# A change to a kernel

A Trainium2 kernel in raw Bass. Each change is traced through the code before it is run; then its result is given, and at the end why.

## The inputs

The reference program's inputs, by name, type and shape:

~~~text
x: float32 [32, 128, 256]
ctx_1024: float32 [32, 128, 256]
g_xattn: float32 [1]
g_ffn: float32 [1]
L0_xattn_wq_w: float32 [256, 256]
L0_xattn_wq_b: float32 [256]
L0_xattn_wk_w: float32 [256, 256]
L0_xattn_wk_b: float32 [256]
L0_xattn_wv_w: float32 [256, 256]
L0_xattn_wv_b: float32 [256]
L0_xattn_dense_w: float32 [256, 256]
L0_xattn_dense_b: float32 [256]
L0_ffn_router_w: float32 [256, 14]
L0_ffn_w1: float32 [14, 256, 512]
L0_ffn_b1: float32 [14, 512]
L0_ffn_w2: float32 [14, 512, 256]
L0_ffn_b2: float32 [14, 256]
~~~

## The kernel

This version passes the check below. Parts that the changes do not touch are left out, as marked.

~~~python
from contextlib import ExitStack
import numpy as np
import concourse.bass as bass
from concourse import mybir
P = 128
B = 32
D = 256
DC = D // P
H = 16
DH = D // H
HQ = 4
QUADS = H // HQ
RT = 32
HT = RT // DH
VB = 32
HG = H // DC
E = 14
F = 512
FC = F // P
TOK = B * P
REGION = TOK + P
HALF = P // 2
MIXED = E
FULL = (TOK // HALF - 1 - MIXED + 1) // 2
SLOTS = FULL + MIXED
R = 5
RING = [0, 1, 2, 0, 1]
EARLY = 2 * R
EARLY_BATCHES = 24
IDLE_ROWS = 13 * P
ROW = D + 2
MEAN = D
RSTD = D + 1
NEG = -1.0e9
EPS = 1e-5
NO_TOKEN = TOK
NAMES = E * REGION + IDLE_ROWS
RANK = D
COUNT = RANK + 32
LINES = COUNT + 16
WIDE = D + E
XLOGIT = D + 16
ROUND = 1.5 * 2.0 ** 23
HEAD_OF = [ch * HG + HT * q + v for q in range(QUADS) for ch in range(DC) for v in range(HT)]
B1_AT = DC * F
B2_AT = B1_AT + FC
UPW = B2_AT + D
# ... lines 48 to 51 left out
ALU = mybir.AluOpType
ACT = mybir.ActivationFunctionType
AX_X = mybir.AxisListType.X
CONST_COLS = {}
FIRST_CONSTS = P + HT
# ... lines 57 to 78 left out
    def __init__(self, i, k):
        self.i, self.k = i, k
        self.n = i * 4 + k
        self.slot = k % 4
        self.par = k % 2
        self.round = i + k // 4
        self.static = isinstance(i, int)
    def ok(self, last=B - 1):
        return not self.static or 0 <= self.n <= last
    def back(self, k):
        return Batch(self.i, self.k - k)
def wait(eng, sem, value):
    if isinstance(value, int) and value <= 0:
        return
    eng.wait_ge(sem, value)
def run_steps(eng, step):
    for t in range(12):
        step(Batch(0, t))
    with eng.Fori(3, B // 4 - 1) as i:
        for j in range(4):
            step(Batch(i, j))
    for t in range(B - 4, B + 2):
        step(Batch(t // 4, t % 4))
def transfers(s, mixed):
    return sum(1 if u < FULL else mixed for u in range(s % R, s + 1, R))
def batch(n):
    return Batch(0, n)
def flamingo_kernel(nc, x, ctxt, gates, wq, wk, wv, wd, wd_turned, bqk, bv, bd, bd_column, rw, w1b, b1, w2, consts, out):
    token_rows = nc.dram_tensor("token_rows", [TOK + P, ROW], F32, kind="Internal").ap()
    token_names = nc.dram_tensor("token_names", [NAMES, 2], I32, kind="Internal").ap()
    x_view = x.rearrange("b s d -> s b d")
    out_rows = out.rearrange("b s d -> (b s) d")
    with ExitStack() as ctx:
        def sb(name, shape, dt=F32):
            return ctx.enter_context(nc.sbuf_tensor(name, shape, dt))
        def sem(name):
            return ctx.enter_context(nc.semaphore(name))
        w_ring = sb("w_ring", [P, R, UPW])
        W2 = sb("W2", [P, E, FC, D])
        C = sb("C", [P, consts.shape[1]])
        def const(name):
            a, b = CONST_COLS[name]
            return C[:, a:b]
# ... lines 122 to 161 left out
        ARENA = 17000
        arena = sb("arena", [P, ARENA])
        taken = [0]
        def part(n):
            taken[0] += n
            assert taken[0] <= ARENA, taken
            return arena[:, taken[0] - n:taken[0]]
# ... lines 169 to 231 left out
        bank = [ctx.enter_context(nc.psum_tensor(f"bank{k}", [P, 512], F32)) for k in range(8)]
# ... lines 233 to 283 left out
        probs_ready = sem("probs_ready")
# ... lines 285 to 317 left out
        counts_done = sem("counts_done")
        table_step = sem("table_step")
        slot_columns = sem("slot_columns")
        slot_lines = sem("slot_lines")
        scalar_waits = sem("scalar_waits")
        tables_ready = sem("tables_ready")
        rows_fetched = [sem(f"rows_fetched{r}") for r in range(R)]
        fetch_named = sem("fetch_named")
# ... lines 326 to 343 left out
        def _(sp):
            def hold(sem_, value):
                wait(sp, sem_, value)
                if not isinstance(value, int):
                    sp.sem_inc(load_waits, 1)
            def load_x(b):
                hold(x_used, b.n - 3)
                hold(xn_ready, b.n - 3)
                sp.dma_start(x_in[:, b.slot, :], x_view[:, bass.ds(b.n, 1), :]
                             .rearrange("s b d -> s (b d)")).then_inc(x_loaded[b.slot], 16)
            def load_c(b):
                hold(v_done, b.n - 3)
                sp.dma_start(c_in[:, b.slot, :, :].rearrange("p c s -> p (c s)"),
                             ctxt[:, bass.ds(b.n, 1), :].rearrange("p b n -> p (b n)")
                             ).then_inc(c_loaded[b.slot], 16)
            def store(b):
                hold(rstd2_ready, b.n + 1)
                sp.dma_start(token_rows[bass.ds(b.n * P, P), :], rows[:, b.slot, :]).then_inc(row_stored[b.slot], 16)
            def load_names(r, s):
                row = sp.value_load(slot_rows[0:1, bass.ds(s, 1)], min_val=0, max_val=NAMES - P)
                sp.dma_start(slot_names[:, bass.ds(s, 1), :].rearrange("p s o -> p (s o)"), token_names[bass.ds(row, P), :]
                             ).then_inc(names_loaded[r], 16)
            def load_half_names(r, s):
                j = s - FULL
                for at, where in ((0, half_rows), (HALF, fixed_rows)):
                    row = sp.value_load(where[0:1, j:j + 1], min_val=0, max_val=NAMES - HALF)
                    sp.dma_start(slot_names[at:at + HALF, s, :], token_names[bass.ds(row, HALF), :]
                                 ).then_inc(names_loaded[r], 16)
            def load_resident(e, behind=0):
                hold(base_ready, behind)
                sp.dma_start(W1[:, e, :], w1b[e, :, 0:DC * F]).then_inc(resident_loaded[e], 16)
            def load_up(r, s):
                ex = sp.value_load(slot_expert[0:1, bass.ds(s, 1)], min_val=0, max_val=E - 1)
                sp.dma_start(w_ring[:, r, :], w1b[bass.ds(ex, 1), :, :].rearrange("e p n -> (e p) n")
                             ).then_inc(up_loaded[r], 16)
# ... lines 379 to 399 left out
            def next_up(s):
                hold(hid_t_ready, s - R + 1)
                hold(base_ready, s - R + 1)
                load_up(s % R, s)
            for r in range(4):
                hold(name_stored[r], 16 * (EARLY_BATCHES // 4) + 16)
            hold(tables_ready, 1)
            load_names(0, 0)
            load_names(1, 1)
# ... lines 409 to 437 left out
            for r in range(4):
                hold(name_stored[r], 16 * (B // 4) + 16)
            hold(tables_ready, 2)
            for s in range(EARLY, FULL):
                if s == EARLY + 2:
# ... lines 443 to 447 left out
            load_resident(7, 16)
            hold(tables_ready, 3)
            for s in range(FULL, SLOTS):
                hold(names_loaded[s % R], 16 * transfers(s - R, 2))
# ... lines 452 to 465 left out
            def blank_out():
                pool.memset(idle_row, 0.0).then_inc(setup_pool, 1)
                pool.memset(no_names, NO_TOKEN).then_inc(setup_pool, 1)
            def write_blanks():
                pool.wait_ge(setup_pool, 2)
                pool.dma_start(token_rows[TOK:TOK + P, :], idle_row).then_inc(idle_written, 16)
                blank = token_names.rearrange("(p n) o -> p (n o)", p=P)
                for r in range(4):
                    n = slice(r * NAMES // P // 2, (r + 1) * NAMES // P // 2)
                    pool.dma_start(blank[:, n], no_names[:, n]).then_inc(name_stored[r], 16)
            def hold(sem_, value):
                wait(pool, sem_, value)
                if not isinstance(value, int):
                    pool.sem_inc(pool_waits, 1)
            def guarded(var, safe, counter):
                pool.tensor_scalar(safe, var, EPS, None, ALU.add).then_inc(counter, 1)
            def inverse_std(b, safe, at, counter, done_):
                hold(counter, b.n + 1)
                pool.tensor_tensor(at, safe, half[:, :], ALU.pow).then_inc(done_, 1)
            def guarded_rows(h):
                hold(moments2_ready, h.n + 1)
                guarded(rows[:, h.slot, RSTD:ROW], guarded2[:, h.slot, :], rstd2_step)
            def inverse_rows(h):
                inverse_std(h, guarded2[:, h.slot, :], rows[:, h.slot, RSTD:ROW], rstd2_step, rstd2_ready)
            def scatter_name(b):
                pool.indirect_dma_start(
                    out=token_names, out_offset=bass.IndirectOffsetOnAxis(ap=pos[:, b.slot:b.slot + 1], axis=0),
                    in_=name[:, b.slot, :], in_offset=None).then_inc(name_stored[b.slot], 16)
# ... lines 494 to 511 left out
            def store(r, s):
                hold(idx_ready, s + 1)
                hold(out_ready, s + 1)
                pool.indirect_dma_start(
                    out=out_rows, out_offset=bass.IndirectOffsetOnAxis(ap=g_name[:, r, 0:1], axis=0),
                    in_=g_out[:, r, :], in_offset=None, bounds_check=TOK - 1, oob_is_err=False
                ).then_inc(out_stored[r], 16)
            early_rows = token_rows[0:EARLY_BATCHES * P, :]
            def fetch_behind(s):
                hold(base_ready, s + 1)
                fetch(s % R, s + R)
# ... lines 523 to 530 left out
            def row_scale(h):
                guarded_rows(h)
                inverse_rows(h)
# ... lines 534 to 541 left out
            def centre(h):
                pool.tensor_scalar(from_mean[:, 1, :], rw_sum[:, :], rows[:, h.slot, MEAN:RSTD], None,
                                   ALU.mult).then_inc(centre_ready, 1)
# ... lines 545 to 617 left out
            def names(g):
                name_pair(g)
                scatter_name(g.back(1))
                scatter_name(g)
            def refetch(s):
                hold(base_ready, s - R + 1)
                fetch(s % R, s, early_rows)
# ... lines 625 to 657 left out
        def _(act):
# ... lines 659 to 667 left out
            def hold(sem_, value):
                wait(act, sem_, value)
                if not isinstance(value, int):
                    act.sem_inc(scalar_waits, 1)
            def load_up(r, s):
                ex = act.value_load(slot_expert[0:1, bass.ds(s, 1)], min_val=0, max_val=E - 1)
                act.dma_start(w_ring[:, r, :], w1b[bass.ds(ex, 1), :, :].rearrange("e p n -> (e p) n")
                              ).then_inc(up_loaded[r], 16)
            def load_half(r, s):
                j = s - FULL
                ex = act.value_load(half_expert[0:1, j:j + 1], min_val=0, max_val=E - 1)
                weights = w1b[bass.ds(ex, 1), :, :].rearrange("e p n -> (e p) n")
                act.dma_start(w_ring[:, r, 0:B2_AT], weights[:, 0:B2_AT]).then_inc(up_loaded[r], 16)
                act.dma_start(w_ring[0:HALF, r, B2_AT:UPW], weights[0:HALF, B2_AT:UPW]).then_inc(up_loaded[r], 16)
                act.dma_start(w_ring[HALF:P, r, B2_AT:UPW], w1b[j, HALF:P, B2_AT:UPW]).then_inc(up_loaded[r], 16)
            def gelu(k, s):
                act.wait_ge(up_loaded[k], 16 * transfers(s, 3))
                act.wait_ge(hid_done, s + 1)
                for ch in range(FC):
                    ins = act.activation(hid_t[:, RING[k], ch, :], hid_bank[k][:, ch * P:(ch + 1) * P], ACT.Gelu,
                                         bias=w_ring[:, k, B1_AT + ch:B1_AT + ch + 1])
                ins.then_inc(hid_t_ready, 1)
            def expert_in(s):
# ... lines 691 to 695 left out
                else:
                    if s + R == FULL:
                        act.wait_ge(tables_ready, 3)
                        act.wait_ge(b1_loaded, 16)
                    load_half(s % R, s + R)
# ... lines 701 to 710 left out
            def half_in(s):
                half_gelu(s)
                if s + R < SLOTS:
                    hold(hid_t_ready, s + 1)
                    hold(base_ready, s + 1)
                    load_half(s % R, s + R)
# ... lines 717 to 724 left out
            def transposed_probs(n, q):
                act.wait_ge(probs_transposed, n.n * 4 + (q + 1))
                wait(act, av_done, n.n)
                act.activation(probs_t[:, q, :, :].rearrange("p v s -> p (v s)"),
                               bank[4 + q % 2][:, :], ACT.Copy).then_inc(probs_t_scalar, 1)
            def transposed_rows(a):
                act.wait_ge(xh_transposed, a.n + 1)
                wait(act, q_done, a.n - 3)
                wait(act, dense_done, a.n - 3)
                act.activation(xh_t[:, a.back(2).slot, :, :].rearrange("p c s -> p (c s)"),
                               bank[6][:, 0:D], ACT.Copy).then_inc(xh_ready, 1)
# ... lines 736 to 752 left out
            def exp_of_logits(e):
                act.wait_ge(shifted_ready, e.n + 1)
                act.activation(exp_logits[:, :, :], shifted[:, :, :], ACT.Exp).then_inc(exp_logits_ready, 2)
# ... lines 756 to 760 left out
                    spread_values(b)
                if a.ok():
                    transposed_rows(a)
                    biased_keys(a)
                if f.ok() and f.par == 1:
                    exp_of_logits(f)
                if b.ok():
                    for q in range(QUADS):
                        exponentials(b, q)
                if b.ok():
                    transposed_probs(b, 2)
            run_steps(act, step)
            last = batch(B - 1)
            transposed_probs(batch(30), 3)
            spread_values(last)
            for q in range(QUADS):
                exponentials(last, q)
            transposed_probs(last, 2)
            transposed_probs(last, 3)
            exp_of_logits(batch(29))
            for k in range(4):
                gelu(k, k)
            exp_of_logits(last)
            gelu(4, 4)
            act.wait_ge(tables_ready, 2)
            for s in range(R, FULL):
                expert_in(s)
            for s in range(FULL, SLOTS):
                half_in(s)
        @block.vector
        def _(dve):
            def cast_constants():
                dve.wait_ge(consts_loaded, 16)
                dve.tensor_copy(rows_of_bf[:, :, :].rearrange("p g q -> p (g q)"), const("rows_of"))
                dve.tensor_copy(later_bf[:, :, :], const("later").rearrange("p (o k) -> p o k", o=1)
                                .to_broadcast([P, HQ, RT]))
                dve.tensor_copy(before_bf[:, :], const("before")).then_inc(consts_cast, 1)
                dve.wait_ge(small_loaded, 48)
                dve.wait_ge(tanh_done, 1)
                dve.tensor_scalar(bd_spread, bd_cols.rearrange("p (c o) -> p c o", o=1).to_broadcast([P, DC, P]),
                                  gate[:, 0:1], None, ALU.mult)
                dve.tensor_copy(bv_rep, bv_sb.rearrange("p (c o) -> p c o", o=1).to_broadcast([P, DC, P])
                                ).then_inc(bv_spread, 1)
            def fold_gate():
                dve.wait_ge(out_bias_done, 1)
                dve.tensor_tensor(resid_bias, bank[5][:, 0:D], bd_rep, ALU.add).then_inc(bv_spread, 1)
                dve.wait_ge(bv_spread, 2)
                dve.tensor_scalar(resid_bias, resid_bias, gate[:, 0:1], None, ALU.mult).then_inc(resid_bias_ready, 1)
                dve.tensor_scalar(wd_sb[:, :, 0:D], wd_sb[:, :, 0:D], gate[:, 0:1], None, ALU.mult).then_inc(wd_scaled, 1)
            def widen_router():
                dve.wait_ge(router_folded, 1)
                dve.tensor_scalar(wd_sb[:, :, D:WIDE], bank[7][:, 0:2 * E].rearrange("p (c e) -> p c e", c=DC),
                                  gate[:, 0:1], None, ALU.mult)
                dve.tensor_copy(rw_sum[:, :], bank[7][:, 32:32 + E]).then_inc(router_wide, 1)
            def keep_router_bias():
                dve.wait_ge(router_bias_done, 1)
                dve.tensor_copy(rw_bias[:, :], bank[7][:, 48:48 + E]).then_inc(router_ready, 1)
            done = [0]
            def link(ins):
                done[0] += 1
                ins.then_inc(table_step, 1)
                dve.wait_ge(table_step, done[0])
            index = const("token")[:, 0:1]
            def place(key_base, size):
                link(dve.tensor_tensor_scan(t_cum, t_one, t_tiles, 0.0, ALU.mult, ALU.add))
                link(dve.scalar_tensor_tensor(t_key, t_cum, float(-size), key_base, ALU.mult, ALU.add))
                link(dve.tensor_scalar(t_past, t_cum, index, None, ALU.is_le))
                link(dve.tensor_tensor(t_at[:, 1:E + 1], t_key, t_past, ALU.mult))
                dve.tensor_reduce(t_e, t_past, axis=AX_X, op=ALU.add)
                link(dve.tensor_reduce(t_c, t_at, axis=AX_X, op=ALU.max))
                link(dve.tensor_scalar(t_row, index, float(size), t_c, ALU.mult, ALU.add))
                dve.tensor_scalar(t_e, t_e, float(E - 1), None, ALU.min).then_inc(slot_columns, 1)
            def early_tiles(stage):
                if stage > 1:
                    dve.wait_ge(table_step, stage - 1)
                if stage == 1:
                    ins = dve.tensor_scalar(t_tiles, bank[5][:, COUNT:COUNT + E], (1 - P) / 2.0, 1.0 / P,
                                            ALU.add, ALU.mult)
                if stage == 2:
                    ins = dve.tensor_scalar(t_tiles, t_tiles, ROUND, -ROUND, ALU.add, ALU.add)
                if stage == 3:
                    ins = dve.tensor_tensor_scan(t_cum, t_one, t_tiles, 0.0, ALU.mult, ALU.add)
                if stage == 4:
                    dve.tensor_scalar(t_past, t_cum, index, None, ALU.is_le)
                    ins = dve.scalar_tensor_tensor(t_key, t_cum, float(-P), const("next_region"), ALU.mult, ALU.add)
                if stage == 5:
                    ins = dve.tensor_tensor(t_at[:, 1:E + 1], t_key, t_past, ALU.mult)
                if stage == 6:
                    dve.tensor_reduce(t_e, t_past, axis=AX_X, op=ALU.add)
                    ins = dve.tensor_reduce(t_c, t_at, axis=AX_X, op=ALU.max)
                if stage == 7:
                    dve.tensor_scalar(t_row, index, float(P), t_c, ALU.mult, ALU.add)
                    ins = dve.tensor_scalar(t_e, t_e, float(E - 1), None, ALU.min)
                ins.then_inc(table_step, 1)
                if stage == 7:
                    dve.sem_inc(slot_columns, 1)
                done[0] = stage
            def take_early():
                dve.tensor_scalar(t_high, t_cum, float(EARLY), None, ALU.min)
                link(dve.tensor_tensor(t_low, t_cum, t_tiles, ALU.subtract))
                link(dve.tensor_scalar(t_low, t_low, float(EARLY), None, ALU.min))
                link(dve.tensor_tensor(t_taken[:, 0:E], t_high, t_low, ALU.subtract))
                dve.tensor_scalar(t_round, t_taken[:, 0:E], ROUND, None, ALU.add)
                dve.tensor_scalar(t_at[:, 0:1], t_taken[:, 0:1], float(P), None, ALU.mult)
                dve.scalar_tensor_tensor(t_key_base, t_taken[:, 1:E + 1], float(P), const("next_region"), ALU.mult, ALU.add)
            def remaining_tiles():
                dve.wait_ge(counts_done, 1)
                link(dve.scalar_tensor_tensor(t_left, t_taken[:, 0:E], float(-P), bank[7][:, 0:E], ALU.mult, ALU.add))
                link(dve.tensor_scalar(t_left, t_left, (HALF - 1) / 2.0, 1.0 / HALF, ALU.add, ALU.mult))
                link(dve.tensor_scalar(t_left, t_left, ROUND, -(ROUND + 1), ALU.add, ALU.add))
                link(dve.tensor_scalar(t_halves, t_left, 0.0, None, ALU.max))
                link(dve.tensor_scalar(t_tiles, t_halves, 0.5, -0.25, ALU.mult, ALU.add))
                link(dve.tensor_scalar(t_tiles, t_tiles, ROUND, -ROUND, ALU.add, ALU.add))
            def take_full():
                dve.wait_ge(slot_lines, 1)
                dve.tensor_scalar(t_high, t_cum, float(FULL - EARLY), None, ALU.min)
                dve.scalar_tensor_tensor(t_fixed, t_taken[:, 0:E], float(P), const("region"), ALU.mult, ALU.add)
                link(dve.tensor_tensor(t_low, t_cum, t_tiles, ALU.subtract))
                link(dve.tensor_scalar(t_low, t_low, float(FULL - EARLY), None, ALU.min))
                link(dve.scalar_tensor_tensor(t_fixed, t_halves, float(HALF), t_fixed, ALU.mult, ALU.add))
                link(dve.tensor_tensor(t_taken[:, 0:E], t_high, t_low, ALU.subtract))
            def half_tiles():
                dve.scalar_tensor_tensor(t_key_base, t_taken[:, 1:E + 1], float(P), t_key_base, ALU.mult, ALU.add)
                dve.scalar_tensor_tensor(t_at[:, 0:1], t_taken[:, 0:1], float(P), t_at[:, 0:1], ALU.mult, ALU.add)
                link(dve.scalar_tensor_tensor(t_tiles, t_taken[:, 0:E], -2.0, t_halves, ALU.mult, ALU.add))
            def table_lines(first, n):
                if first:
                    dve.wait_ge(slot_lines, 1)
                dve.tensor_copy(slot_table[0:1, :, first:first + n],
                                bank[5][0:1, LINES:LINES + 2 * n].rearrange("p (k s) -> p k s", k=2)
                                ).then_inc(tables_ready, 1)
            def half_lines():
                dve.wait_ge(slot_lines, 2)
                dve.tensor_copy(half_table[0:1, 2, :], t_fixed[0:1, :])
                dve.tensor_copy(half_table[0:1, 0:2, :],
                                bank[5][0:1, LINES:LINES + 2 * MIXED].rearrange("p (k s) -> p k s", k=2)
                                ).then_inc(tables_ready, 1)
            def up(r, s, at=bank[3]):
                dve.wait_ge(gx_transposed, s + 1)
                dve.tensor_copy(g_xt[:, RING[r], :, :].rearrange("p c s -> p (c s)"), at[:, 0:D]).then_inc(gx_ready, 1)
            def norm(r, s):
                dve.wait_ge(rows_fetched[r], s // R * 16 + 16)
                wait(dve, gx_transposed, s - 1)
                dve.tensor_scalar(g_xn[:, RING[r], :], g_rows[:, r, 0:D], g_rows[:, r, MEAN:RSTD], g_rows[:, r, RSTD:ROW],
                                  ALU.subtract, ALU.mult).then_inc(gx_normed, 1)
            def start_out(r, s):
                wait(dve, out_stored[r], s // R * 16)
                dve.tensor_copy(g_name[:, r, :], slot_names[:, bass.ds(s, 1), :].rearrange("p s o -> p (s o)")
                                ).then_inc(idx_ready, 1)
                dve.wait_ge(up_loaded[r], 16 * transfers(s, 3))
                dve.wait_ge(idx_ready, s + 1)
                dve.scalar_tensor_tensor(g_out[:, r, :], w_ring[:, r, B2_AT:B2_AT + D], g_name[:, r, 1:2].bitcast(F32),
                                         g_rows[:, r, 0:D], ALU.mult, ALU.add).then_inc(base_ready, 1)
            def result(r, s):
                dve.wait_ge(base_ready, s + 1)
                dve.wait_ge(y_done, s + 1)
                dve.scalar_tensor_tensor(g_out[:, r, :], y_bank[r][:, 0:D], g_name[:, r, 1:2].bitcast(F32),
                                         g_out[:, r, :], ALU.mult, ALU.add).then_inc(out_ready, 1)
            def hidden(s):
                j = s - FULL
                dve.wait_ge(half_hid_done, j + 1)
                wait(dve, hid_turned, j - 1)
                dve.tensor_copy(u_sb[:, s % 2, :], bank[5][:, :]).then_inc(hidden_ready, 1)
            def full_slot(s):
                start_out((s + 1) % R, s + 1)
                up((s + 2) % R, s + 2)
                norm((s + 3) % R, s + 3)
                if s == FULL - 2:
                    hidden(FULL)
                    up((s + 3) % R, s + 3)
                result(s % R, s)
            def mixed_slot(s):
                if s + 3 < SLOTS:
                    norm((s + 3) % R, s + 3)
                if s + 1 < SLOTS:
                    start_out((s + 1) % R, s + 1)
                if s + 2 < SLOTS:
                    hidden(s + 2)
                if s + 3 < SLOTS:
                    up((s + 3) % R, s + 3)
                result(s % R, s)
            def maxima(b, q):
                dve.wait_ge(scores_ready, b.n + 1)
                dve.tensor_reduce(negmax[:, b.par, q * HQ:(q + 1) * HQ],
                                  bank[q][:, :].rearrange("p (v k) -> p v k", v=HQ),
                                  axis=AX_X, op=ALU.max, negate=True).then_inc(max_ready, 1)
            def transposed_probs(b, q):
                dve.wait_ge(probs_transposed, b.n * 4 + (q + 1))
                wait(dve, av_done, b.n)
                dve.tensor_copy(probs_t[:, q, :, :].rearrange("p v s -> p (v s)"),
                                bank[4 + q % 2][:, :]).then_inc(probs_t_vector, 1)
            def normed(n):
                dve.wait_ge(rstd_ready, n.n + 1)
                dve.tensor_scalar(xn[:, n.par, :], x_in[:, n.slot, :], moments[:, n.slot, 0:1], rstd[:, n.slot, 1:2],
                                  ALU.subtract, ALU.mult).then_inc(xn_ready, 1)
            def reciprocals():
                dve.tensor_copy(rinv_t, bank[5][:, 0:D]).then_inc(rinv_t_ready, 1)
            def normalise(c):
                dve.wait_ge(rinv_t_ready, c.n + 1)
                dve.wait_ge(av_done, c.n + 1)
                wait(dve, dense_done, c.n)
                dve.tensor_tensor(attn_t, bank[7][:, 0:D], rinv_t, ALU.mult).then_inc(attn_ready, 1)
            def residual(c, at=bank[0]):
                dve.wait_ge(dense_done, c.n + 1)
                dve.wait_ge(given_ready, c.n + 1)
                dve.scalar_tensor_tensor(scaled[:, :], at[:, XLOGIT:XLOGIT + E], rstd[:, c.slot, 2:3],
                                         given[:, c.slot, :], ALU.mult, ALU.add).then_inc(logits_scaled, 1)
                dve.wait_ge(x_used, c.n + 1)
                wait(dve, row_stored[c.slot], c.round * 16)
                dve.tensor_tensor(rows[:, c.slot, 0:D], at[:, 0:D], x_biased[:, c.slot, :],
                                  ALU.add).then_inc(x2_ready, 1)
                wait(dve, logits_ready, c.n - 3)
                dve.wait_ge(logits_scaled, c.n + 1)
                dve.tensor_tensor(summed[:, c.slot, :], at[:, D:WIDE], scaled[:, :], ALU.add).then_inc(logits_summed, 1)
            def finish_logits(h):
                dve.wait_ge(logits_ready, h.n)
                dve.wait_ge(logits_summed, h.n + 1)
                dve.scalar_tensor_tensor(centred[:, :], rw_sum[:, :], rows[:, h.slot, MEAN:RSTD],
                                         summed[:, h.slot, :], ALU.mult, ALU.subtract).then_inc(logits_centred, 1)
                dve.wait_ge(rstd2_ready, h.n + 1)
                dve.wait_ge(logits_centred, h.n + 1)
                dve.tensor_scalar(logits[:, h.slot, :], centred[:, :], rows[:, h.slot, RSTD:ROW], -1.0,
                                  ALU.mult, ALU.mult).then_inc(logits_ready, 1)
            def reciprocal(b):
                dve.wait_ge(probs_ready, b.n * H + H)
                wait(dve, rinv_rep_ready, b.n)
                dve.reciprocal(rinv[:, :], rsum[:, b.par, :]).then_inc(rinv_ready, 1)
            def rank_copy(f):
                dve.wait_ge(onehot_ready, f.n + 1)
                return dve.tensor_tensor(rank_at[:, :, :],
                                        bank[5][:, RANK:RANK + 2 * E].rearrange("p (r e) -> p r e", r=2),
                                        const("region").rearrange("p (o e) -> p o e", o=1)
                                        .to_broadcast([P, 2, E]), ALU.add)
            def close_route(f, mixed):
                base = (f.n - 1) * 4
                dve.wait_ge(exp_logits_ready, f.n + 1)
                dve.tensor_reduce(exp_sum[:, :], exp_logits[:, :, :], axis=AX_X,
                                  op=ALU.add).then_inc(route_step, 1)
                dve.tensor_tensor(pair_seen[:, :], onehot[:, 0, :], onehot[:, 1, :],
                                  ALU.add).then_inc(route_step, 1)
                dve.wait_ge(mixed_ready, mixed)
                dve.tensor_tensor(rank_at[:, :, :], rank_at[:, :, :], onehot[:, :, :],
                                  ALU.mult).then_inc(route_step, 1)
                dve.wait_ge(route_step, base + 5)
                dve.reciprocal(exp_inv[:, :], exp_sum[:, :]).then_inc(route_step, 1)
                dve.wait_ge(route_step, base + 6)
                if not (f.static and f.n == B - 1):
                    dve.tensor_tensor(seen[:, :], seen[:, :], pair_seen[:, :], ALU.add).then_inc(seen_ready, 2)
                dve.wait_ge(route_step, base + 7)
                dve.tensor_reduce(pos_f[:, :], rank_at[:, :, :], axis=AX_X,
                                  op=ALU.add).then_inc(pos_summed, 2)
                dve.wait_ge(route_step, base + 8)
                for n in (f.back(1), f):
                    wait(dve, name_stored[n.slot], n.round * 16 + 16)
                dve.tensor_scalar(name[:, f.slot - 1:f.slot + 1, 1].bitcast(F32),
                                  exp_inv[:, :], gate[:, 1:2], None, ALU.mult).then_inc(weight_ready, 2)
                dve.wait_ge(pos_summed, f.n + 1)
                dve.tensor_copy(pos[:, f.slot - 1:f.slot + 1], pos_f[:, :]).then_inc(pos_ready, 2)
            def choose(e):
                pair = logits[:, e.slot - 1:e.slot + 1, :]
                base = (e.n - 1) * 4
                dve.wait_ge(logits_ready, e.n + 1)
                dve.tensor_reduce(route_max[:, :], pair, axis=AX_X, op=ALU.max).then_inc(route_step, 1)
                dve.wait_ge(route_step, base + 1)
                top = route_max[:, :].rearrange("p (r o) -> p r o", o=1).to_broadcast([P, 2, E])
                dve.tensor_tensor(route_eq[:, :, :], pair, top, ALU.is_equal).then_inc(route_step, 1)
                dve.tensor_tensor(shifted[:, :, :], pair, top, ALU.subtract).then_inc(shifted_ready, 2)
                dve.wait_ge(route_step, base + 2)
                dve.tensor_tensor(route_order[:, :, :], route_eq[:, :, :],
                                  const("first").rearrange("p (o e) -> p o e", o=1).to_broadcast([P, 2, E]),
                                  ALU.mult).then_inc(route_step, 1)
                dve.wait_ge(route_step, base + 3)
                dve.tensor_reduce(route_pick[:, :], route_order[:, :, :], axis=AX_X,
                                  op=ALU.max).then_inc(route_step, 1)
                dve.wait_ge(route_step, base + 4)
                dve.tensor_tensor(onehot[:, :, :], route_order[:, :, :],
                                  route_pick[:, :].rearrange("p (r o) -> p r o", o=1).to_broadcast([P, 2, E]),
                                  ALU.is_equal).then_inc(onehot_ready, 2)
            def row_stats(c):
                dve.wait_ge(x2_ready, c.n + 1)
                dve.bn_stats(stats2[:, c.slot, :], rows[:, c.slot, 0:D]).then_inc(stats2_done, 1)
            def row_moments(c):
                dve.wait_ge(stats2_done, c.n + 1)
                dve.sem_inc(vector_waits, 1)
                dve.bn_aggr(rows[:, c.slot, MEAN:ROW], stats2[:, c.slot, :]).then_inc(moments2_ready, 1)
            def step(t):
                a, a1, a2, b, c, h, e, f = t, t.back(1), t.back(2), t.back(3), t.back(4), t.back(5), t.back(5), t.back(6)
                if b.ok():
                    maxima(b, 0)
                if c.ok():
                    dve.wait_ge(mixed_done, t.n - 3)
                if c.ok():
                    reciprocals()
                if b.ok():
                    maxima(b, 1)
                    maxima(b, 2)
                if c.ok():
                    normalise(c)
                if a1.ok():
                    wait(dve, xh_transposed, a1.n - 1)
                    normed(a1)
                if b.static and b.n == 0:
                    widen_router()
                if c.ok():
                    if t.static and t.n == 31:
                        table_lines(0, EARLY)
                    if t.static and t.n == 30:
                        early_tiles(1)
                        dve.wait_ge(table_step, 1)
                    if f.ok() and f.par == 1:
                        rank_copy(f).then_inc(mixed_ready, 1)
                    else:
                        dve.sem_inc(mixed_ready, 1)
                if b.ok():
                    transposed_probs(b, 0)
                if t.static and t.n == 30:
                    early_tiles(2)
                if b.ok():
                    maxima(b, 3)
                if b.static and b.n == 0:
                    keep_router_bias()
                if t.static and t.n == 30:
                    early_tiles(3)
                if a2.ok():
                    if a2.static and a2.n == 0:
                        dve.wait_ge(bqk_loaded, 16)
                    dve.wait_ge(q_done, a2.n + 1)
                    wait(dve, scores_ready, a2.n - 1)
                    for ch in range(DC):
                        ins = dve.tensor_scalar(q_t[:, a2.par, ch, :], bank[6][:, ch * P:(ch + 1) * P],
                                                bqk_sb[:, ch:ch + 1], float(DH) ** -0.5, ALU.add, ALU.mult)
                    ins.then_inc(q_ready, 1)
                    if a2.static and a2.n == 0:
                        cast_constants()
                        fold_gate()
                if t.static and t.n == 30:
                    early_tiles(4)
                if t.static and t.n == 30:
                    early_tiles(5)
                if c.ok():
                    residual(c)
                if t.static and t.n == 30:
                    early_tiles(6)
                if b.ok():
                    transposed_probs(b, 1)
                if b.ok():
                    reciprocal(b)
                if t.static and t.n == 30:
                    early_tiles(7)
                if f.ok() and f.par == 1:
                    close_route(f, t.n - 3)
                if e.ok() and e.par == 1:
                    choose(e)
                if c.ok():
                    row_stats(c)
                if a.ok():
                    dve.wait_ge(x_loaded[a.slot], (a.round + 1) * 16)
                    dve.bn_stats(stats[:, a.slot, :], x_in[:, a.slot, :]).then_inc(stats_done, 1)
                if c.ok():
                    row_moments(c)
                if a.ok():
                    dve.wait_ge(stats_done, a.n + 1)
                    wait(dve, given_ready, a.n - 3)
                    dve.sem_inc(vector_waits, 1)
                    dve.bn_aggr(moments[:, a.slot, :], stats[:, a.slot, :]).then_inc(moments_ready, 1)
            dve.memset(t_one, 1.0)
            dve.memset(t_at, 0.0)
            dve.memset(t_taken, 0.0)
            run_steps(dve, step)
            last = batch(B - 1)
            maxima(last, 0)
            dve.wait_ge(mixed_done, 31)
            reciprocals()
            maxima(last, 1)
            maxima(last, 2)
            norm(0, 0)
            normalise(batch(30))
            maxima(last, 3)
            dve.sem_inc(mixed_ready, 1)
            up(0, 0, bank[6])
            transposed_probs(last, 0)
            norm(1, 1)
            residual(batch(30), bank[7])
            transposed_probs(last, 1)
            up(1, 1, bank[6])
            reciprocal(last)
            finish_logits(batch(29))
            row_stats(batch(30))
            choose(batch(29))
            row_moments(batch(30))
            norm(2, 2)
            up(2, 2)
            dve.wait_ge(mixed_done, 32)
            reciprocals()
            rank_copy(batch(29)).then_inc(mixed_ready, 1)
            normalise(last)
            finish_logits(batch(30))
            start_out(0, 0)
            residual(last, bank[7])
            row_stats(last)
            row_moments(last)
            result(0, 0)
            norm(3, 3)
            close_route(batch(29), 32)
            finish_logits(last)
            up(3, 3)
            start_out(1, 1)
            choose(last)
            norm(4, 4)
            result(1, 1)
            up(4, 4)
            start_out(2, 2)
            take_early()
            start_out(3, 3)
            dve.wait_ge(mixed_done, 33)
            rank_copy(last).then_inc(mixed_ready, 1)
            close_route(last, 33)
            norm(0, 5)
            remaining_tiles()
            up(0, 5)
            place(t_key_base, P)
            result(2, 2)
            norm(1, 6)
            start_out(4, 4)
            table_lines(EARLY, FULL - EARLY)
            result(3, 3)
            up(1, 6)
            start_out(0, 5)
            for s in range(4, EARLY - 1):
                result(s % R, s)
                norm((s + 3) % R, s + 3)
                start_out((s + 2) % R, s + 2)
                up((s + 3) % R, s + 3)
            norm(2, 12)
            result(4, 9)
            for s in range(EARLY, FULL - 1):
                full_slot(s)
                if s == EARLY + 1:
                    take_full()
                if s == EARLY + 2:
                    half_tiles()
                if s == EARLY + 3:
                    place(t_key_base, HALF)
                if s == EARLY + 4:
                    half_lines()
            for s in range(FULL - 1, SLOTS):
                mixed_slot(s)
        @block.tensor
        def _(pe):
            def counts(at, pair):
                ins = pe.matmul(at, ones_bf[:, :], seen[:, :], start=True, stop=not pair)
                if pair:
                    for r in range(2):
                        ins = pe.matmul(at, ones_bf[:, :], onehot[:, r, :], start=False, stop=(r == 1))
                return ins
            def lines(n, which):
                pe.wait_ge(slot_columns, which)
                pe.matmul(bank[5][0:1, LINES:LINES + n], t_row, ident[:, 0:n], start=True, stop=True)
                return pe.matmul(bank[5][0:1, LINES + n:LINES + 2 * n], t_e, ident[:, 0:n], start=True, stop=True)
            def up_in(r, s, at=bank[3]):
                pe.wait_ge(gx_normed, s + 1)
                if not (isinstance(s, int) and s == 0):
                    pe.wait_ge(gx_ready, s)
                for ch in range(DC):
                    ins = pe.transpose(at[:, ch * P:(ch + 1) * P], g_xn[:, RING[r], ch * P:(ch + 1) * P], ident)
                ins.then_inc(gx_transposed, 1)
            def expert(s):
                return pe.value_load(slot_expert[0:1, bass.ds(s, 1)], min_val=0, max_val=E - 1)
# ... lines 1229 to 1258 left out
            def turn(s):
                pe.wait_ge(hidden_ready, s - FULL + 1)
                for ch in range(FC):
                    ins = pe.transpose(turned_bank[s % 2][:, ch * P:(ch + 1) * P], u_sb[:, s % 2, ch * P:(ch + 1) * P], ident)
                ins.then_inc(hid_turned, 1)
            def half_expert_of(s):
                return pe.value_load(half_expert[0:1, s - FULL:s - FULL + 1], min_val=0, max_val=E - 1)
# ... lines 1266 to 1297 left out
                    for q in range(QUADS):
                        rt = slice(RT * q, RT * q + RT)
                        pe.matmul(bank[q][:, :].rearrange("p (v k) -> p v k", v=HQ)[:, :, g * RT:(g + 1) * RT],
                                  rows_of_bf[rt, g, :], later_bf[rt, :, :], start=(g == 0), stop=False)
                for ch in range(DC):
                    for q in range(QUADS):
                        rt = slice(RT * q, RT * q + RT)
                        ins = pe.matmul(bank[q][:, ch * HT * P:(ch + 1) * HT * P], q_t[rt, b.par, ch, :],
                                        k_masked[rt, b.par, ch, :, :].rearrange("p v k -> p (v k)"),
                                        start=False, stop=(ch == DC - 1))
                ins.then_inc(scores_ready, 1)
            def transpose_probs(b, q):
                for v in range(HQ):
                    pe.wait_ge(probs_ready, b.n * H + q * HQ + v + 1)
                    ins = pe.transpose(bank[4 + q % 2][:, v * P:(v + 1) * P], probs[:, q, v, :], ident)
                ins.then_inc(probs_transposed, 1)
            def attend(c):
                for q in range(QUADS):
                    g, e_ = q // HT, q % HT
                    for j in range(HQ):
                        ins = pe.matmul(bank[7][VB * j:VB * (j + 1), g * P:(g + 1) * P],
                                        values[:, c.slot, e_, g * HQ + j, :], probs_t[:, q, j, :],
                                        start=(e_ == 0), stop=(e_ == 1))
                ins.then_inc(av_done, 1)
            def fold_router():
                pe.wait_ge(router_loaded, 16)
                pe.wait_ge(v_raw_ready, 1)
                for half_ in range(DC):
                    for ch in range(DC):
                        pe.matmul(bank[7][:, half_ * E:(half_ + 1) * E], wd_turned_sb[:, ch, half_ * P:(half_ + 1) * P],
                                  rw_sb[:, ch, :], start=(ch == 0), stop=(ch == DC - 1))
                for ch in range(DC):
                    ins = pe.matmul(bank[7][:, 32:32 + E], ones, rw_sb[:, ch, :], start=(ch == 0), stop=(ch == DC - 1))
                ins.then_inc(router_folded, 1)
            def router_bias():
                pe.wait_ge(router_wide, 1)
                for ch in range(DC):
                    pe.matmul(bank[7][:, 48:48 + E], bv_rep[:, ch, :], wd_sb[:, ch, D:WIDE], start=(ch == 0), stop=False)
                for ch in range(DC):
                    ins = pe.matmul(bank[7][:, 48:48 + E], bd_spread[:, ch, :], rw_sb[:, ch, :],
                                    start=False, stop=(ch == DC - 1))
                ins.then_inc(router_bias_done, 1)
            def ranks():
                at = bank[5][:, RANK:RANK + 2 * E]
                pe.matmul(at, before_bf[:, :], onehot[:, :, :].rearrange("p r e -> p (r e)"),
                          start=True, stop=False)
                pe.matmul(at[:, E:2 * E], ones_bf[:, :], onehot[:, 0, :], start=False, stop=False)
                for r in range(2):
                    ins = pe.matmul(at[:, r * E:(r + 1) * E], ones_bf[:, :], seen[:, :],
                                    start=False, stop=(r == 1))
                return ins
            def transpose_reciprocals():
                for ch in range(DC):
                    ins = pe.transpose(bank[5][:, ch * P:(ch + 1) * P], rinv_rep[:, ch * P:(ch + 1) * P], ident)
                return ins
            def dense(c, at=bank[0]):
                for ch in range(DC):
                    pe.matmul(at[:, XLOGIT:XLOGIT + E], xh_t[:, c.back(2).slot, ch, :], rw_sb[:, ch, :],
                              start=(ch == 0), stop=(ch == DC - 1))
                pe.wait_ge(attn_ready, c.n + 1)
                for ch in range(DC):
                    ins = pe.matmul(at[:, 0:WIDE], attn_t[:, ch * P:(ch + 1) * P], wd_sb[:, ch, :],
                                    start=(ch == 0), stop=(ch == DC - 1))
                ins.then_inc(dense_done, 1)
            def step(t):
                a1, a, b, c, f = (t.back(k) for k in (1, 2, 3, 4, 6))
                def projected(at, w, src):
                    for half_ in range(DC):
                        for ch in range(DC):
                            ins = pe.matmul(bank[6][:, at + half_ * P:at + (half_ + 1) * P],
                                            w[:, ch, half_ * P:(half_ + 1) * P], src[:, ch, :],
                                            start=(ch == 0), stop=(ch == DC - 1))
                    return ins
                if b.static and b.n == 0:
                    pe.wait_ge(out_w_loaded, 16 * 2)
                    pe.wait_ge(bv_spread, 1)
                    for ch in range(DC):
                        ins = pe.matmul(bank[5][:, 0:D], bv_rep[:, ch, :], wd_sb[:, ch, 0:D], start=(ch == 0), stop=(ch == DC - 1))
                    ins.then_inc(out_bias_done, 1)
                    pe.wait_ge(consts_cast, 1)
                if b.ok():
                    pe.wait_ge(q_ready, b.n + 1)
                    pe.wait_ge(k_masked_ready, b.n + 1)
                    wait(pe, x2_ready, b.n - 1)
                    wait(pe, logits_summed, b.n - 1)
                    scores(b)
                if c.ok():
                    pe.wait_ge(probs_t_scalar, c.n * 2 + 2)
                if f.ok() and f.par == 1:
                    pe.wait_ge(onehot_ready, f.n + 1)
                    wait(pe, seen_ready, f.n - 1)
                    ranks()
                if t.static and t.n == 30:
                    pe.wait_ge(seen_ready, EARLY_BATCHES)
                    counts(bank[5][:, COUNT:COUNT + E], pair=False)
                if t.static and t.n == 31:
                    lines(EARLY, 1)
                if c.ok():
                    pe.wait_ge(rinv_rep_ready, c.n + 1)
                    transpose_reciprocals().then_inc(mixed_done, 1)
                    pe.wait_ge(probs_t_vector, c.n * 2 + 2)
                    pe.wait_ge(v_raw_ready, c.n + 2)
                    attend(c)
                if a.ok():
                    if a.static and a.n == 0:
                        keep_warm(4)
                        pe.wait_ge(q_w_loaded, 16)
                    pe.wait_ge(xh_ready, a.n + 1)
                    pe.wait_ge(k_ready, a.n + 1)
                    projected(0, wq_sb, xh_t[:, t.slot, :, :]).then_inc(q_done, 1)
                if b.static and b.n == 0:
                    fold_router()
                if b.ok():
                    transpose_probs(b, 0)
                if b.static and b.n == 0:
                    router_bias()
                if c.ok():
                    if c.static and c.n == 0:
                        pe.wait_ge(wd_scaled, 1)
                    dense(c)
                if b.ok():
                    if b.static and b.n == 0:
                        pe.wait_ge(bv_spread, 2)
                    wait(pe, mixed_ready, t.n - 3)
                    transpose_probs(b, 1)
                if a.ok():
                    if a.static and a.n == 0:
                        pe.wait_ge(v_w_loaded, 16)
                    if a.static and a.n == 1:
                        pe.wait_ge(router_ready, 1)
                    for ch in range(DC):
                        ins = pe.matmul(bank[7][:, D:2 * D], c_in[:, a.slot, ch, :], wv_sb[:, ch, :],
                                        start=(ch == 0), stop=(ch == DC - 1))
                    ins.then_inc(v_done, 1)
                if b.ok():
                    pe.wait_ge(probs_t_vector, b.n * 2 + 1)
                    transpose_probs(b, 2)
                if a1.ok():
                    if a1.static and a1.n == 0:
                        pe.wait_ge(k_w_loaded, 16)
                    if a.ok():
                        pe.wait_ge(q_ready, a.n + 1)
                    pe.wait_ge(c_loaded[a1.slot], (a1.round + 1) * 16)
                    projected(D, wk_sb, c_in[:, a1.slot, :, :]).then_inc(k_done, 1)
                    if a1.static and a1.n == 0:
                        pe.wait_ge(ident_loaded, 16)
                    pe.wait_ge(xn_ready, a1.n + 1)
                    for ch in range(DC):
                        ins = pe.transpose(bank[6][:, ch * P:(ch + 1) * P], xn[:, a1.par, ch * P:(ch + 1) * P], ident)
                    ins.then_inc(xh_transposed, 1)
                if b.ok():
                    pe.wait_ge(probs_t_vector, b.n * 2 + 2)
                    transpose_probs(b, 3)
            def keep_warm(n):
                wide = ones_bf[:, :].rearrange("p (o k) -> p o k", o=1).to_broadcast([P, HQ, P])
                for _ in range(n):
                    pe.matmul(bank[7][:, :].rearrange("p (v k) -> p v k", v=HQ), ones_bf[:, :], wide,
                              start=True, stop=True)
            pe.wait_ge(ones_written, 1)
            keep_warm(13)
            run_steps(pe, step)
            last = batch(B - 1)
            pe.wait_ge(q_ready, B)
            pe.wait_ge(k_masked_ready, B)
            pe.wait_ge(x2_ready, 30)
            pe.wait_ge(logits_summed, 30)
            scores(last)
            pe.wait_ge(probs_t_scalar, 62)
            pe.wait_ge(rinv_rep_ready, 31)
            transpose_reciprocals().then_inc(mixed_done, 1)
            pe.wait_ge(probs_t_vector, 62)
            pe.wait_ge(v_raw_ready, B)
            attend(batch(30))
            up_in(0, 0, bank[6])
            transpose_probs(last, 0)
            pe.wait_ge(attn_ready, 31)
            dense(batch(30), bank[7])
            pe.wait_ge(mixed_ready, 31)
            transpose_probs(last, 1)
            up(0, 0)
            pe.wait_ge(probs_t_vector, 63)
            transpose_probs(last, 2)
            up_in(1, 1, bank[6])
            pe.wait_ge(probs_t_vector, 64)
            transpose_probs(last, 3)
            up(1, 1)
            up_in(2, 2)
            pe.wait_ge(probs_t_scalar, 64)
            pe.wait_ge(onehot_ready, 30)
            pe.wait_ge(seen_ready, 28)
            ranks()
# ... lines 1489 to 1528 left out
def kernel(x, ctx_1024, g_xattn, g_ffn, L0_xattn_wq_w, L0_xattn_wq_b, L0_xattn_wk_w, L0_xattn_wk_b,
# ... lines 1530 to 1533 left out
    def in_chunks(w):
        return np.asarray(w).reshape(-1, P, w.shape[-1]).transpose(1, 0, 2)
    def column(v):
        return np.asarray(v).reshape(-1, P).T
    def dims(slots):
        return np.concatenate([np.arange(HEAD_OF[q * HQ + j] * DH, (HEAD_OF[q * HQ + j] + 1) * DH) for q, j in slots])
# ... lines 1540 to 1565 left out
    aps = [nc.dram_tensor(name, a.shape, mybir.dt.from_np(a.dtype), kind="ExternalInput").ap()
           for name, a in arrays.items()]
    out = nc.dram_tensor("out", (B, P, D), F32, kind="ExternalOutput").ap()
# ... lines 1569 to 1572 left out
~~~

## The check

Each version is built for the chip and then run in the instruction-level simulator with its race detector on. The run must end, and the outputs must be finite and agree with the reference within bounds. A version can fail by a data race, a semaphore race, a deadlock, NaN or inf, wrong values, a read of memory that it has not written, or a refusal by the build. The simulator fills memory that was never written with NaN and refuses most reads of bytes that still belong to an earlier tile.

## Change 1, to the kernel above

~~~diff
--- before.py
+++ after.py
@@ -853,6 +853,7 @@
                     ins = dve.tensor_scalar(t_e, t_e, float(E - 1), None, ALU.min)
                 ins.then_inc(table_step, 1)
                 if stage == 7:
+                    dve.wait_ge(table_step, stage)
                     dve.sem_inc(slot_columns, 1)
                 done[0] = stage
             def take_early():
@@ -1062,8 +1063,9 @@
                 if b.static and b.n == 0:
                     widen_router()
                 if c.ok():
-                    if t.static and t.n == 31:
+                    if t.static and t.n == 32:
                         table_lines(0, EARLY)
+                        dve.wait_ge(tables_ready, 1)
                     if t.static and t.n == 30:
                         early_tiles(1)
                         dve.wait_ge(table_step, 1)
@@ -1093,26 +1095,26 @@
                     if a2.static and a2.n == 0:
                         cast_constants()
                         fold_gate()
-                if t.static and t.n == 30:
-                    early_tiles(4)
-                if t.static and t.n == 30:
-                    early_tiles(5)
                 if c.ok():
                     residual(c)
-                if t.static and t.n == 30:
-                    early_tiles(6)
                 if b.ok():
                     transposed_probs(b, 1)
+                if t.static and t.n == 31:
+                    early_tiles(4)
                 if b.ok():
                     reciprocal(b)
-                if t.static and t.n == 30:
-                    early_tiles(7)
+                if t.static and t.n == 31:
+                    early_tiles(5)
                 if f.ok() and f.par == 1:
                     close_route(f, t.n - 3)
                 if e.ok() and e.par == 1:
                     choose(e)
+                if t.static and t.n == 31:
+                    early_tiles(6)
                 if c.ok():
                     row_stats(c)
+                if t.static and t.n == 31:
+                    early_tiles(7)
                 if a.ok():
                     dve.wait_ge(x_loaded[a.slot], (a.round + 1) * 16)
                     dve.bn_stats(stats[:, a.slot, :], x_in[:, a.slot, :]).then_inc(stats_done, 1)
@@ -1390,7 +1392,7 @@
                 if t.static and t.n == 30:
                     pe.wait_ge(seen_ready, EARLY_BATCHES)
                     counts(bank[5][:, COUNT:COUNT + E], pair=False)
-                if t.static and t.n == 31:
+                if t.static and t.n == 32:
                     lines(EARLY, 1)
                 if c.ok():
                     pe.wait_ge(rinv_rep_ready, c.n + 1)
~~~

### Trace

1. The hunks in order.
- `early_tiles`, stage 7: `dve.wait_ge(table_step, stage)` is added before `dve.sem_inc(slot_columns, 1)`.
- DVE `step`: `table_lines(0, EARLY)` moves from t=31 to t=32 and gains `dve.wait_ge(tables_ready, 1)`. It touches `bank[5]` columns 304 to 323 and `slot_table`.
- DVE `step`: stages 4 to 7 move from t=30 to t=31, behind `transposed_probs(b, 1)`, `reciprocal`, `choose` and `row_stats`. They write t_past, t_key, t_at, t_e, t_c and t_row.
- PE `step`: `lines(EARLY, 1)` moves from t=31 to t=32.

2. Do t=31 and t=32 exist as static steps? `range(B - 4, B + 2)` gives 28 to 33. At t=32 the batch is (8, 0), so c=28 is ok, b=29, a1=31, f=26 (even) and a=32 (not ok). The guarded blocks are emitted exactly once on both engines. The DVE one sits under `if c.ok()`, which holds.

3. Is `table_step` still consistent? Stages 1, 2 and 3 at t=30 bring it to 3. Stage 4 at t=31 waits 3, stage 5 waits 4, stage 6 waits 5 and stage 7 waits 6. The new wait asks for 7, which the increment on t_e just above gives. `done[0]` becomes 7, and the first `link` in `take_early` waits 8. No `link` is called between stages 3 and 7, so no number shifts.

4. Does anything overwrite the intermediates now held across a step? `close_route` (f=25), `residual`, `reciprocal` and the others printed for t=30 and t=31 name none of the t_ buffers. The t_tiles value left `bank[5]` at stage 1, and that read is unmoved. Later probability transposes over COUNT therefore harm nothing.

5. Is t_row complete when PE reads it? A bare sem_inc on a sequencer does not signal completion of earlier engine work. Here it follows the wait for 7, which is carried by t_e, and t_row was issued ahead of t_e on DVE's strict FIFO. `pe.wait_ge(slot_columns, which)` with 1 then orders the matmuls. The second increment comes only from `place`, after the loops.

6. Can PE write LINES of `bank[5]` at t=32 without a conflict? The last full user is batch 28: q=1, then q=3. PE could transpose q=3 only after `probs_t_vector` reached 58, so DVE has read q=1. The ACT read of q=3 is covered by `pe.wait_ge(probs_t_scalar, c.n * 2 + 2)`, which is 58 and precedes `lines`. f=26 is even, so no `ranks()` runs in this step. The t=31 rank copy incremented mixed_ready to 28, which PE awaited at t=31. The bank is free.

7. `table_lines(0, EARLY)` skips the slot_lines wait. What orders its read? DVE waits `mixed_done` for 29 at t=32. That count sits on PE's `transpose_reciprocals()`, issued after `lines`. As the Trainium skill's TensorE page states, matmuls complete in program order, so the lines have landed. The transposes write columns 0 to 255 only and leave 304 to 323 alone.

8. What keeps PE's next write off the bank during the read? At t=31, rank_copy carried the mixed_ready increment. At t=32 the else branch is a bare `dve.sem_inc(mixed_ready, 1)`, so a read still in flight could meet `transpose_probs(b, 1)` in `bank[5]`. The added wait on tables_ready 1 closes exactly that. Its increment is on the copy itself, and other increments (2 and 3) come later on the same queue. The reciprocal copy is older in the FIFO and is also awaited through rinv_t_ready in `normalise`. The mixed_ready total stays 29.

9. Is there a cycle? PE at t=32 awaits stage 7 of DVE t=31. Before that stage DVE needs mixed_done 28, scores 29, q_done 30, dense_done 28 and the q=1 transposes of batch 28. All are issued in PE t=31 or earlier. PE's tail of t=31 needs `probs_t_vector` 58, which comes from `transposed_probs(b, 1)`, ahead of stage 4. No printed edge points back.

10. SP consumers of tables_ready 1: `load_names(0, 0)` now starts later. Before its table copy DVE now additionally needs x_loaded of batch 31 and row_stored of batch 23. The SP `step` that issues those is left out, as is Pool's `step`, so their order against this hold cannot be checked. Nothing printed places them behind it. `slot_table` has no earlier writer, and readers still wait for the same counts.

11. Weighing: every moved read and write keeps an ordering line. The riskiest access is the DVE copy from `bank[5]` at t=32 beside the bare mixed_ready increment, closed by `dve.wait_ge(tables_ready, 1)`. The residual doubt is a deadlock through the unseen SP or Pool steps. The forecast is a pass.

Verdict before the run: it passes the check (chance of passing: 86 in 100).

### Result

The version passed the check. It also gave the right result on a Trainium2 chip.

## Why change 1 passed

A near version failed with a data race:

~~~text
PsumBankConflict: PSUM bank conflict (core 0): PE WRITE(bank5) and the earlier DVE READ(bank5) both use PSUM bank 5, partitions 0-31, and nothing orders them: the earlier instruction is DVE instruction #780 and engine PE is only synchronized with DVE instructions through #778.
Prior Instruction I-5689 : DVE TensorCopy out=[dt.int32@slot_table_set:[[50, 1], [25, 2], [1, 10]]] in=[dt.float32@bank5_set+304:[[512, 1], [1, 20]]]  update:S[tables_ready]++1
[cut]
~~~

From that version to this one:

~~~diff
--- before.py
+++ after.py
@@ -1066,4 +1066,5 @@
                     if t.static and t.n == 32:
                         table_lines(0, EARLY)
+                        dve.wait_ge(tables_ready, 1)
                     if t.static and t.n == 30:
                         early_tiles(1)
~~~

The weak place is `table_lines(0, EARLY)` at t=32. It reads `bank[5]` columns 304 to 323, and PE later refills that bank with `transpose_probs(b, 1)`, gated by `wait(pe, mixed_ready, t.n - 3)`, here 29. At t=32, f=26 is even, so the increment is the bare `dve.sem_inc(mixed_ready, 1)`. The deciding rule is on the Trainium skill's PSUM page: a sequencer instruction waits only for earlier work to be dispatched, so its increment does not signal completion. The added `dve.wait_ge(tables_ready, 1)` needs the increment carried by the table copy itself, and it stands ahead of that sem_inc.

The near version lacks only this line. Its message names the DVE TensorCopy from `bank5_set+304` into `slot_table_set`, instruction #780 with `update:S[tables_ready]++1`, while PE is synchronized only through #778. The PE write is likely batch 29's q=1 transpose; the message does not name its instruction.

Before the change the copy stood at t=31, where f=25 is odd. There `rank_copy(f).then_inc(mixed_ready, 1)` followed the copy on DVE's strict FIFO and carried the increment PE awaited.

The move also drops another cover: at t=31 PE awaited onehot_ready 26, issued after stage 7. At t=32 there is no such wait, and `dve.wait_ge(table_step, stage)` takes its place. Its absence was not run.

The trace in hindsight. The forecast was right. Step 8 decided it: it found the bare mixed_ready increment at t=32 and the tables_ready wait that closes it, which the near version's message confirms. Its counts hold: mixed_done 29, mixed_ready 29, probs_t_scalar 58, table_step 7. Step 10 left the SP and Pool steps open because their lines are left out; the pass settles that they form no deadlock in the simulated build, and the chip run ended with the right result.

To carry over. When a PSUM read moves to a loop trip of other parity, check whether the increment that frees the bank there is carried by a later engine instruction or is a bare `sem_inc`. In the second case look for a wait on the read's own completion before it.
